# A change to a kernel

A Trainium2 kernel in raw Bass. Each change is traced through the code before it is run; then its result is given, and at the end why.

## The inputs

From the reference program:

~~~python
kernel_name = 'mk_xattn_seq_d1_seqx_r2_da25b8'
~~~

The reference program's inputs, by name, type and shape:

~~~text
x: float32 [4, 2048, 512]
ctx_1024: float32 [4, 77, 512]
mask_BxSxS2_bk1: bool [4, 2048, 77]
L0_xattn_wq: float32 [512, 512]
L0_xattn_wk: float32 [512, 512]
L0_xattn_wv: float32 [512, 512]
L0_xattn_wo: float32 [512, 512]
L0_xattn_gamma: float32 [512]
L0_xattn_beta: float32 [512]
~~~

## The kernel

This version passes the check below. Parts that the changes do not touch are left out, as marked.

~~~python
import numpy as np
import concourse.bass as bass
from concourse import mybir
from contextlib import ExitStack
P = 128
NB, LQ, D, H, HD, LK = 4, 2048, 512, 16, 32, 77
KT = D // P
T = NB * LQ // P
NBLK = T // 4
TB = LQ // P
GW = 4 * LK
NG = 4
HH = H // 2
KM = 64
KR = 16
SCALE = float(np.float32(1.0) / np.sqrt(np.float32(HD)))
EPS = 1e-5
MASKED = -3.0e38
XR = 2
NX = 3
YS = 2
STEPS = [(t, 4, half) for t in range(0, T - 4, 4) for half in range(2)]
STEPS += [(t, 2, half) for t in (T - 4, T - 2) for half in range(2)]
STEP_OF = {(t + r, half): e for e, (t, n, half) in enumerate(STEPS) for r in range(n)}
E = len(STEPS)
FIRST = {t: STEP_OF[t - 4, 0] for t in range(4, T - 4, 4)}
SECOND = {t: STEP_OF[t - 5, 1] for t in range(5, T - 4, 4)}
LAG = 5
LAST = T - 8
VFIN = T - 6
def slot(o):
    return o % 2 if o < LAST else 2 + o - LAST
def consts(o):
    return 3 * o if o < VFIN else 3 * VFIN + 2 * (o - VFIN)
def cross_attention_layernorm(nc, x, xT, ctxT, mask, wq, wk, wv, wo, gamma, beta, out):
    f32, f32r, u8 = mybir.dt.float32, mybir.dt.float32r, mybir.dt.uint8
    ALU = mybir.AluOpType
    ACT = mybir.ActivationFunctionType
    AX = mybir.AxisListType
    x_v = x.rearrange("(t p) d -> t p d", p=P)
    out_v = out.rearrange("(t p) d -> t p d", p=P)
    def w_v(w):
        return w.rearrange("(k p) n -> p k n", p=P)
    ctx = ExitStack()
    with ctx:
        def sb(name, shape, dt=f32):
            return ctx.enter_context(nc.sbuf_tensor(name, shape, dt))
        def sem(name):
            return ctx.enter_context(nc.semaphore(name))
# ... lines 50 to 53 left out
        kh = sb("kh", [P, NG, NB, GW], f32r)
        kl = sb("kl", [P, NG, NB, GW], f32r)
        vm = sb("vm", [P, NB, 2, 4, HD])
        vr = sb("vr", [P, NB, 2, 4, HD])
        msk = sb("msk", [P, 2, TB, LK], u8)
        poison = sb("poison", [P, T])
        pf = sb("pf", [P, 2, TB])
# ... lines 61 to 72 left out
        ptr = sb("ptr", [P, 2, 5, D])
# ... lines 74 to 80 left out
        with ExitStack() as start:
            def early(name, shape):
                return start.enter_context(nc.sbuf_tensor(name, shape, f32))
# ... lines 84 to 92 left out
        ah = sb("ah", [P, NG, D], f32r)
        al = sb("al", [P, NG, D], f32r)
        qh, ql = (qh0, qh1), (ql0, ql1)
        def z_of(o):
            return z[:, o % 2] if o < VFIN else wv_sb[:, o - VFIN] if o < VFIN + KT else xraw[:, o - VFIN - KT]
        def y_of(o):
            return y[:, o % YS] if o < LAST else z_of(o)
        bank = [ctx.enter_context(nc.psum_tensor(f"bank{i}", [P, 512], f32)) for i in range(8)]
        SB, PTB, AVB, MB = bank[0:2], bank[2:4], bank[4:6], bank[6:8]
# ... lines 102 to 110 left out
        p_k, p_v, p_q, p_s, p_tp, p_pv, p_o = (
            sem(n) for n in ("p_k", "p_v", "p_q", "p_s", "p_tp", "p_pv", "p_o"))
        a_w, a_k, a_v, a_xh, a_qh, a_pt, a_exp, a_ah, a_ap = (
            sem(n) for n in ("a_w", "a_k", "a_v", "a_xh", "a_qh", "a_pt", "a_exp", "a_ah", "a_ap"))
        v_z, v_w, v_k, v_pf, v_ps, v_ql, v_st, v_max, v_sum, v_rec, v_al, v_res, v_bs, v_bn, v_y = (
            sem(n) for n in ("v_z", "v_w", "v_k", "v_pf", "v_ps", "v_ql", "v_st", "v_max", "v_sum", "v_rec",
                             "v_al", "v_res", "v_bs", "v_bn", "v_y"))
        g_z, g_vz, g_id, g_xl, g_norm, g_c, g_ap, g_y = (
            sem(n) for n in ("g_z", "g_vz", "g_id", "g_xl", "g_norm", "g_c", "g_ap", "g_y"))
        misc = [("q", i) for i in range(4)]
        for t in range(T):
            o = [("o", t - LAG)] if t >= LAG else []
            q = [("q", t + 4)] if t + 4 < T else []
            misc += q + o if t in SECOND else o + q
        misc += [("o", o) for o in range(T - LAG, T)]
        place = {use: n for n, use in enumerate(misc)}
        def misc_bank(use):
            return MB[place[use] % 2]
        def misc_free(pe, use):
            n = place[use] - 2
            if n < 0:
                return
            kind, i = misc[n]
            reader = {"q": v_ql, "o": v_res}[kind]
            pe.wait_ge(reader, i + 1)
        def av_bank(e, gi):
            return (SB if e == E - 1 else AVB)[gi]
        def columns(e):
            t, n, _ = STEPS[e]
            return slice((t % 4) * P, (t % 4 + n) * P)
        block = ctx.enter_context(nc.Block())
        @block.sync
        def _(sp):
            for k in range(KT):
                sp.dma_start(ctx_sb[:, k, :], ctxT[:, k, :]).then_inc(d_k[k], 16)
                sp.dma_start(wk_sb[:, k, :], w_v(wk)[:, k, :]).then_inc(d_k[k], 16)
            def load_slice(n):
                if n >= NX:
                    sp.wait_ge(g_xl, n - NX + 1)
                sp.dma_start(xraw[:, n % NX, :], xT[n // KT, :, n % KT, :]).then_inc(d_xt[n % NX], 16)
            def load_res(t):
                if t >= XR:
                    sp.wait_ge(v_res, t - XR + 1)
                sp.dma_start(xres[:, t % XR], x_v[t]).then_inc(d_xr[t % XR], 16)
            def load_mask(b):
                if b >= 2:
                    sp.wait_ge(v_st, NG * TB * (b - 1))
                    sp.wait_ge(v_ps, b - 1)
                sp.dma_start(msk[:, b % 2].rearrange("p t k -> p (t k)"),
                             mask[:, b * TB * LK:(b + 1) * TB * LK]).then_inc(d_msk[b % 2], 16)
            def place_v(b0, b1, done):
                bs = slice(b0, b1)
                for e in range(2):
                    sp.dma_start(vm[KM * e:KM * e + KM, bs].rearrange("p b h s d -> p (b h s) d"),
                                 vs[0:KM, bs, :, :, e, :].rearrange("p b h s d -> p (b h s) d")).then_inc(done, 16)
                    for s in range(4):
                        row = KM * e + KR * s
                        sp.dma_start(vr[row + KM + KR - LK:row + KR, bs, :, s, :].rearrange("p b h d -> p (b h) d"),
                                     vs[KM:LK, bs, :, s, e, :].rearrange("p b h d -> p (b h) d")).then_inc(done, 16)
            for k in range(KT):
                sp.dma_start(wq_raw[:, k, :], w_v(wq)[:, k, :]).then_inc(d_wq[k], 16)
                load_slice(k)
            sp.dma_start(wv_sb[:], w_v(wv)).then_inc(d_wv, 16)
            load_mask(0)
            for n in range(4, 8):
                load_slice(n)
            sp.dma_start(wo_raw[:], w_v(wo)).then_inc(d_wo, 16)
            for t in range(XR):
                load_res(t)
            sp.dma_start(gam[:], gamma.partition_broadcast(P)).then_inc(d_gb, 16)
            sp.dma_start(bet[:], beta.partition_broadcast(P)).then_inc(d_gb, 16)
            load_mask(1)
            for n in range(8, 10):
                load_slice(n)
            for t in range(T + 3):
                if t + 10 < 4 * NBLK:
                    load_slice(t + 10)
                if t == 1:
                    sp.wait_ge(g_vz, 1)
                    sp.wait_ge(a_v, 1)
                    place_v(0, 1, d_vm[0])
                if t == 3:
                    sp.wait_ge(a_v, NB)
                    place_v(1, NB, d_vm[1])
                if t in (TB + 1, 2 * TB + 1):
                    load_mask(t // TB + 1)
                o = t - LAG - 2
                if 0 <= o < LAST:
                    sp.wait_ge(g_y, o + 1)
                    sp.dma_start(out_v[o], y_of(o)).then_inc(d_y[o % YS], 16)
                if 0 <= t - LAG < T - XR:
                    load_res(t - LAG + XR)
# ... lines 203 to 212 left out
        def _(pe):
# ... lines 214 to 220 left out
            def project_v(b):
                if b == 0:
                    pe.wait_ge(d_wv, 16)
                if b >= 2:
                    pe.wait_ge(a_v, b - 1)
                for k in range(KT):
                    last = nc.tensor.matmul(AVB[b % 2][0:LK, :], ctx_sb[:, k, b * LK:(b + 1) * LK], wv_sb[:, k, :],
                                            start=(k == 0), stop=(k == KT - 1))
                last.then_inc(p_v, 1)
            def project_q(i):
                blk, m = i // 4, i % 4
                misc_free(pe, ("q", i))
                if i >= 4:
                    pe.wait_ge(g_xl, 4 * (blk + 1))
                o = misc_bank(("q", i))
                n = 0
                for k in range(KT):
                    if i == 0:
                        pe.wait_ge(v_w, k + 1)
                        pe.wait_ge(g_xl, k + 1)
                    for w, s in ((wqh, xh), (wqh, xl), (wql, xh)):
                        last = nc.tensor.matmul(o[:], w[:, k, m * P:(m + 1) * P], s[:, blk % 2, k, :],
                                                start=(n == 0), stop=(n == 3 * KT - 1))
                        n += 1
                last.then_inc(p_q, 1)
            def scores(t, groups):
                blk, r = t // 4, t % 4
                for g in groups:
                    i = NG * t + g
                    if t == 0:
                        pe.wait_ge(v_k, 4 * g + 4)
                    pe.wait_ge(v_ql, 4 * blk + g + 1)
                    if i >= 2:
                        pe.wait_ge(v_st, i - 1)
                    o = SB[i % 2][:, 0:GW]
                    for n, (w, s) in enumerate(((qh, kh), (qh, kl), (ql, kh))):
                        last = nc.tensor.matmul(o, w[blk % 2][:, g, r * P:(r + 1) * P], s[:, g, t // TB, :],
                                                start=(n == 0), stop=(n == 2))
                    last.then_inc(p_s, 1)
            def transpose_p(t, half):
                n = 2 * t + half
                pe.wait_ge(g_norm, n + 1)
                if n >= 1:
                    pe.wait_ge(a_pt, n)
                for s in range(4):
                    last = nc.tensor.transpose(PTB[0][:, s * P:(s + 1) * P], pn[:, half, s, :], ident[:])
                last.then_inc(p_tp, 1)
                nc.tensor.transpose(PTB[1][:, 0:P], pn[:, half, 4, :], ident[:]).then_inc(p_tp, 1)
            def weigh_v(e):
                t, n, half = STEPS[e]
                b, cols = t // TB, columns(e)
                if e == 0:
                    pe.wait_ge(d_vm[0], 160)
                    pe.wait_ge(d_vm[1], 160)
                pe.wait_ge(a_pt, 2 * (t + n - 1) + half + 1)
                if e == 0:
                    pe.wait_ge(a_v, NB)
                elif e < E - 1:
                    pe.wait_ge(v_al, 2 * e)
                else:
                    pe.wait_ge(v_st, NG * T)
                for v, first in ((vm, True), (vr, False)):
                    for j in range(4):
                        for gi in range(2):
                            rows = slice(KM * gi, KM * gi + KM)
                            c = j if first else 4
                            mm = nc.tensor.matmul(av_bank(e, gi)[HD * j:HD * (j + 1), 0:n * P], v[rows, b, half, j, :],
                                                  ptr[rows, half, c, cols], start=first, stop=not first)
                            if not first and j == 3:
                                mm.then_inc(p_pv, 1)
            def project_o(t):
                r = t % 4
                misc_free(pe, ("o", t))
                o = misc_bank(("o", t))
                n = 0
                for k in range(KT):
                    pe.wait_ge(v_al, 2 * STEP_OF[t, k // 2] + k % 2 + 1)
                    for w, s in ((ah, woh), (ah, wol), (al, woh)):
                        last = nc.tensor.matmul(o[:], w[:, k, r * P:(r + 1) * P], s[:, k, :],
                                                start=(n == 0), stop=(n == 3 * KT - 1))
                        n += 1
                last.then_inc(p_o, 1)
            for i in range(4):
                project_q(i)
            for t in range(T - 4):
                scores(t, (0, 1))
                if t == 0:
                    project_v(0)
                if t == 1:
                    pe.wait_ge(g_id, 2)
                if t in SECOND:
                    project_q(t + 4)
                    weigh_v(SECOND[t])
                elif t >= LAG:
                    project_o(t - LAG)
                if t >= 1:
                    transpose_p(t - 1, 0)
                scores(t, (2, 3))
                if t < 3:
                    project_v(t + 1)
                if t in SECOND:
                    if t == LAG:
                        pe.wait_ge(a_w, KT + 1)
                        pe.wait_ge(v_w, KT + 1)
                    project_o(t - LAG)
                else:
                    project_q(t + 4)
                if t in FIRST:
                    weigh_v(FIRST[t])
                if t >= 1:
                    transpose_p(t - 1, 1)
            scores(T - 4, (0, 1))
            project_o(T - 9)
            transpose_p(T - 5, 0)
            scores(T - 4, (2, 3))
            weigh_v(E - 6)
            transpose_p(T - 5, 1)
            scores(T - 3, (0, 1))
            transpose_p(T - 4, 0)
            weigh_v(E - 5)
            scores(T - 3, (2, 3))
            project_o(T - 8)
            transpose_p(T - 4, 1)
            project_o(T - 7)
            scores(T - 2, (0, 1))
            transpose_p(T - 3, 0)
            scores(T - 2, (2, 3))
            project_o(T - 6)
            transpose_p(T - 3, 1)
            scores(T - 1, (0, 1))
            weigh_v(E - 4)
            transpose_p(T - 2, 0)
            scores(T - 1, (2, 3))
            weigh_v(E - 3)
            project_o(T - 5)
            transpose_p(T - 2, 1)
            transpose_p(T - 1, 0)
            project_o(T - 4)
            transpose_p(T - 1, 1)
            weigh_v(E - 2)
            project_o(T - 3)
            weigh_v(E - 1)
            project_o(T - 2)
            project_o(T - 1)
        @block.scalar
        def _(act):
            def keep(dst, src):
                return nc.scalar.activation(dst, src, ACT.Copy)
            def keep_x(n):
                act.wait_ge(d_xt[n % NX], 16 * (n // NX + 1))
                if n // KT >= 2:
                    act.wait_ge(p_q, 4 * (n // KT - 1))
                keep(xh[:, n // KT % 2, n % KT, :], xraw[:, n % NX, :]).then_inc(a_xh, 1)
            def keep_q(i):
                blk, m = i // 4, i % 4
                act.wait_ge(p_q, i + 1)
                if i == 4:
                    act.wait_ge(v_w, KT)
                if blk >= 2:
                    act.wait_ge(p_s, 4 * NG * (blk - 1))
                keep(qh[blk % 2][:, m, :], misc_bank(("q", i))[:]).then_inc(a_qh, 1)
            def keep_pt(t, half):
                n = 2 * t + half
                cols = slice((t % 4) * P, (t % 4 + 1) * P)
                act.wait_ge(p_tp, 2 * n + 1)
                if t >= 4:
                    act.wait_ge(p_pv, 2 * STEP_OF[t // 4 * 4 - 4, half] + 2)
                keep(ptr[:, half, 0:4, cols], PTB[0][:].rearrange("p (c q) -> p c q", c=4))
                act.wait_ge(p_tp, 2 * n + 2)
                keep(ptr[:, half, 4, cols], PTB[1][:, 0:P]).then_inc(a_pt, 1)
            def exps(t, half):
                act.wait_ge(v_max, 2 * t + half + 1)
                for h in range(HH * half, HH * half + HH):
                    s = pr[:, h, :]
                    last = nc.scalar.activation(s, s, ACT.Exp, bias=nm[:, t % 2, h:h + 1], scale=1.0)
                last.then_inc(a_exp, 1)
            def keep_a(e):
                t, n, half = STEPS[e]
                for gi in range(2):
                    act.wait_ge(p_pv, 2 * e + gi + 1)
                    if t >= 4:
                        act.wait_ge(p_o, t + n - 4)
                    keep(ah[:, 2 * half + gi, columns(e)], av_bank(e, gi)[:, 0:n * P]).then_inc(a_ah, 1)
            def standardise(o):
                e = slot(o)
                act.wait_ge(g_c, consts(o) + 3)
                if YS <= o < LAST:
                    act.wait_ge(d_y[o % YS], 16 * (o // YS))
                nc.scalar.activation(y_of(o), z_of(o), ACT.Identity, bias=rs[:, e, 2:3],
                                     scale=rs[:, e, 1:2]).then_inc(a_ap, 1)
            def keep_k(g):
                act.wait_ge(p_k, g + 1)
                for j in range(4):
                    rows = slice(32 * j, 32 * j + 32)
                    nc.scalar.activation(kh[rows, g, :, j * LK:(j + 1) * LK],
                                         bank[g][rows, 0:NB * LK].rearrange("p (b k) -> p b k", b=NB), ACT.Copy,
                                         scale=SCALE).then_inc(a_k, 1)
            def keep_v(b):
                act.wait_ge(p_v, b + 1)
                keep(vs[0:LK, b].rearrange("p h s e d -> p (h s e d)"), AVB[b % 2][0:LK, :]).then_inc(a_v, 1)
            for k in range(KT):
                act.wait_ge(d_wq[k], 16)
                keep(wqh[:, k, :], wq_raw[:, k, :]).then_inc(a_w, 1)
                keep_x(k)
            act.wait_ge(v_z, 1)
            keep_k(0)
            keep_k(1)
# ... lines 428 to 435 left out
            keep_q(3)
            act.wait_ge(d_wo, 16)
            keep(woh[:], wo_raw[:]).then_inc(a_w, 1)
            for t in range(T - 4):
                if t >= 1 and t - 1 not in SECOND:
                    keep_q(t + 3)
                if t - 1 in FIRST:
                    keep_a(FIRST[t - 1])
                if t >= 2:
                    keep_pt(t - 2, 1)
                if t + 8 < 4 * NBLK:
# ... lines 447 to 449 left out
                exps(t, 0)
                if t < 3:
                    keep_v(t)
                if t in SECOND:
                    keep_q(t + 4)
                    keep_a(SECOND[t])
                if t >= 1:
                    keep_pt(t - 1, 0)
                if t == 2:
                    keep_v(3)
                exps(t, 1)
            keep_q(T - 1)
            keep_pt(T - 6, 1)
            standardise(T - 10)
            exps(T - 4, 0)
            keep_pt(T - 5, 0)
            exps(T - 4, 1)
            keep_a(E - 6)
            keep_pt(T - 5, 1)
            standardise(T - 9)
            exps(T - 3, 0)
            keep_pt(T - 4, 0)
            keep_a(E - 5)
            exps(T - 3, 1)
            keep_pt(T - 4, 1)
            standardise(T - 8)
            exps(T - 2, 0)
            keep_pt(T - 3, 0)
            exps(T - 2, 1)
            standardise(T - 7)
            keep_pt(T - 3, 1)
            exps(T - 1, 0)
            keep_a(E - 4)
            keep_pt(T - 2, 0)
            exps(T - 1, 1)
            keep_a(E - 3)
            keep_pt(T - 2, 1)
            keep_pt(T - 1, 0)
            keep_pt(T - 1, 1)
            keep_a(E - 2)
            keep_a(E - 1)
        @block.vector
        def _(dve):
            nc.vector.memset(kh[:].bitcast(f32), 0.0).then_inc(v_z, 1)
            def low_k(g):
                for j in range(4):
                    rows = slice(32 * j, 32 * j + 32)
                    dve.wait_ge(a_k, 4 * g + j + 1)
                    nc.vector.scalar_tensor_tensor(
                        out=kl[rows, g, :, j * LK:(j + 1) * LK],
                        in0=bank[g][rows, 0:NB * LK].rearrange("p (b k) -> p b k", b=NB), scalar=SCALE,
                        in1=kh[rows, g, :, j * LK:(j + 1) * LK].bitcast(f32), op0=ALU.mult,
                        op1=ALU.subtract).then_inc(v_k, 1)
            def mask_all(b):
                ts = slice(b * TB, (b + 1) * TB)
                nc.vector.tensor_reduce(pf[:, 0], msk[:, b % 2], AX.X, ALU.min).then_inc(v_pf, 1)
                dve.wait_ge(v_pf, 2 * b + 1)
                nc.vector.tensor_scalar(pf[:, 1], pf[:, 0], MASKED, 10.0, ALU.mult, ALU.mult).then_inc(v_pf, 1)
                dve.wait_ge(v_pf, 2 * b + 2)
                nc.vector.tensor_tensor(poison[:, ts], pf[:, 1], pf[:, 1], ALU.subtract).then_inc(v_ps, 1)
            def low_q(i):
                blk, m = i // 4, i % 4
                dve.wait_ge(a_qh, i + 1)
                nc.vector.tensor_tensor(ql[blk % 2][:, m, :], misc_bank(("q", i))[:],
                                        qh[blk % 2][:, m, :].bitcast(f32), ALU.subtract).then_inc(v_ql, 1)
            def mask_max(t, half):
                b = t // TB
                if half == 0:
                    dve.wait_ge(d_msk[b % 2], 16 * (b // 2 + 1))
                if t >= 1:
                    dve.wait_ge(g_norm, 2 * (t - 1) + half + 1)
                for g in (2 * half, 2 * half + 1):
                    i = NG * t + g
                    dve.wait_ge(p_s, i + 1)
                    nc.vector.scalar_tensor_tensor(
                        out=pr[:, 4 * g:4 * g + 4, :],
                        in0=msk[:, b % 2, t % TB, :].unsqueeze(1).broadcast_to([P, 4, LK]), scalar=MASKED,
                        in1=SB[i % 2][:, 0:GW].rearrange("p (h k) -> p h k", h=4),
                        op0=ALU.mult, op1=ALU.add).then_inc(v_st, 1)
                dve.wait_ge(v_st, NG * t + 2 * half + 2)
                nc.vector.tensor_reduce(nm[:, t % 2, HH * half:HH * half + HH], pr[:, HH * half:HH * half + HH, :],
                                        AX.X, ALU.max, negate=True).then_inc(v_max, 1)
            def row_sums(t, half):
                hs = slice(HH * half, HH * half + HH)
                n = 2 * t + half + 1
                dve.wait_ge(a_exp, n)
                nc.vector.tensor_reduce(sm[:, t % 2, hs], pr[:, hs, :], AX.X, ALU.add).then_inc(v_sum, 1)
                dve.wait_ge(v_sum, n)
                nc.vector.reciprocal(rec[:, t % 2, hs], sm[:, t % 2, hs]).then_inc(v_rec, 1)
            def low_a(e):
                t, n, half = STEPS[e]
                for gi in range(2):
                    g, cols = 2 * half + gi, columns(e)
                    dve.wait_ge(a_ah, 2 * e + gi + 1)
                    nc.vector.tensor_tensor(al[:, g, cols], av_bank(e, gi)[:, 0:n * P], ah[:, g, cols].bitcast(f32),
                                            ALU.subtract).then_inc(v_al, 1)
            def residual(o):
                e = slot(o)
                dve.wait_ge(p_o, o + 1)
                dve.wait_ge(d_xr[o % XR], 16 * (o // XR + 1))
                if 2 <= o < VFIN:
                    dve.wait_ge(a_ap, o - 1)
                nc.vector.tensor_tensor(z_of(o), misc_bank(("o", o))[:], xres[:, o % XR, :],
                                        ALU.add).then_inc(v_res, 1)
                dve.wait_ge(v_res, o + 1)
                nc.vector.bn_stats(st[:, e], z_of(o)).then_inc(v_bs, 1)
                dve.wait_ge(v_bs, o + 1)
                nc.vector.bn_aggr(mv[:, e], st[:, e]).then_inc(v_bn, 1)
            def finish_1(o):
                dve.wait_ge(v_bn, o + 1)
                nc.vector.scalar_tensor_tensor(out=y_of(o), in0=z_of(o), scalar=mv[:, slot(o), 0:1], in1=gam[:],
                                               op0=ALU.subtract, op1=ALU.mult).then_inc(v_y, 1)
            def finish_2(o):
                dve.wait_ge(v_y, 2 * (o - VFIN) + 1)
                dve.wait_ge(g_c, consts(o) + 2)
                nc.vector.scalar_tensor_tensor(out=y_of(o), in0=y_of(o), scalar=rs[:, slot(o), 1:2], in1=bet[:],
                                               op0=ALU.mult, op1=ALU.add).then_inc(v_y, 1)
            for k in range(KT):
                dve.wait_ge(a_w, k + 1)
                nc.vector.tensor_tensor(wql[:, k, :], wq_raw[:, k, :], wqh[:, k, :].bitcast(f32),
                                        ALU.subtract).then_inc(v_w, 1)
            dve.wait_ge(g_z, 1)
            low_k(0)
            low_k(1)
# ... lines 574 to 579 left out
            for t in range(T - 4):
                if t >= 1:
                    row_sums(t - 1, 1)
                if t in SECOND:
                    low_a(FIRST[t - 1])
                mask_max(t, 0)
                if t == 0:
                    dve.wait_ge(a_w, KT + 1)
                    nc.vector.tensor_tensor(wol[:], wo_raw[:], woh[:].bitcast(f32), ALU.subtract).then_inc(v_w, 1)
                if t >= 1 and t - 1 not in SECOND:
                    low_q(t + 3)
                if t in SECOND:
                    low_q(t + 4)
                    low_a(SECOND[t])
                mask_max(t, 1)
                row_sums(t, 0)
                if t >= LAG:
                    residual(t - LAG)
                if t % TB == 2:
                    mask_all(t // TB)
            row_sums(T - 5, 1)
            mask_max(T - 4, 0)
            low_q(T - 1)
            mask_max(T - 4, 1)
            row_sums(T - 4, 0)
            residual(T - 9)
            row_sums(T - 4, 1)
            low_a(E - 6)
            mask_max(T - 3, 0)
            low_a(E - 5)
            mask_max(T - 3, 1)
            row_sums(T - 3, 0)
            residual(T - 8)
            row_sums(T - 3, 1)
            mask_max(T - 2, 0)
            residual(T - 7)
            mask_max(T - 2, 1)
            row_sums(T - 2, 0)
            residual(T - 6)
            row_sums(T - 2, 1)
            mask_max(T - 1, 0)
            low_a(E - 4)
            mask_max(T - 1, 1)
            row_sums(T - 1, 0)
            low_a(E - 3)
            row_sums(T - 1, 1)
            finish_1(T - 6)
            finish_2(T - 6)
            residual(T - 5)
            finish_1(T - 5)
            residual(T - 4)
            finish_2(T - 5)
            finish_1(T - 4)
            low_a(E - 2)
            finish_2(T - 4)
            low_a(E - 1)
            residual(T - 3)
            finish_1(T - 3)
            finish_2(T - 3)
# ... lines 639 to 645 left out
        def _(pool):
# ... lines 647 to 650 left out
            nc.gpsimd.affine_select(out=ident[:], in_=ident[:], compare_op=ALU.not_equal, fill=1.0, base=0,
                                    pattern=[[-1, P]], channel_multiplier=1).then_inc(g_id, 1)
            nc.gpsimd.memset(vr[:], 0.0).then_inc(g_vz, 1)
            def low_x(n):
                pool.wait_ge(a_xh, n + 1)
                if n // KT >= 2:
                    pool.wait_ge(p_q, 4 * (n // KT - 1))
                nc.gpsimd.tensor_tensor(xl[:, n // KT % 2, n % KT, :], xraw[:, n % NX, :],
                                        xh[:, n // KT % 2, n % KT, :].bitcast(f32), ALU.subtract).then_inc(g_xl, 1)
            def normalise(t, half):
                hs = slice(HH * half, HH * half + HH)
                pool.wait_ge(v_rec, 2 * t + half + 1)
                if t >= 1:
                    pool.wait_ge(p_tp, 2 * (2 * (t - 1) + half) + 2)
                nc.gpsimd.tensor_tensor(pn[:, half, 0:4, :].rearrange("p s (e k) -> p (s e) k", e=2), pr[:, hs, 0:KM],
                                        rec[:, t % 2, hs].unsqueeze(2).broadcast_to([P, HH, KM]), ALU.mult)
                nc.gpsimd.tensor_tensor(pn[:, half, 4, :].rearrange("p (e s k) -> p s e k", e=2, s=4),
                                        pr[:, hs, LK - KR:LK].rearrange("p (s e) k -> p s e k", e=2),
                                        rec[:, t % 2, hs].rearrange("p (s e) -> p s e", e=2).unsqueeze(3)
                                        .broadcast_to([P, 4, 2, KR]), ALU.mult).then_inc(g_norm, 1)
            def deviation(o):
                e = slot(o)
                pool.wait_ge(v_ps, o // TB + 1)
                pool.wait_ge(v_bn, o + 1)
                if 2 <= o < LAST:
                    pool.wait_ge(a_ap, o - 1)
                nc.gpsimd.tensor_scalar(rs[:, e, 0:1], mv[:, e, 1:2], EPS, poison[:, o:o + 1], ALU.add,
                                        ALU.add).then_inc(g_c, 1)
                pool.wait_ge(g_c, consts(o) + 1)
                nc.gpsimd.tensor_tensor(rs[:, e, 1:2], rs[:, e, 0:1], mhalf[:], ALU.pow).then_inc(g_c, 1)
                if o < VFIN:
                    pool.wait_ge(g_c, consts(o) + 2)
                    nc.gpsimd.tensor_scalar(rs[:, e, 2:3], mv[:, e, 0:1], -1.0, rs[:, e, 1:2], ALU.mult,
                                            ALU.mult).then_inc(g_c, 1)
            def gain_and_shift(o):
                pool.wait_ge(a_ap, o + 1)
                nc.gpsimd.tensor_tensor(y_of(o), y_of(o), gam[:], ALU.mult).then_inc(g_ap, 1)
                pool.wait_ge(g_ap, o + 1)
                nc.gpsimd.tensor_tensor(y_of(o), y_of(o), bet[:], ALU.add).then_inc(g_y, 1)
# ... lines 690 to 700 left out
                if t + 8 < 4 * NBLK:
                    low_x(t + 8)
                normalise(t, 0)
            deviation(T - 10)
            normalise(T - 5, 1)
            gain_and_shift(T - 11)
            normalise(T - 4, 0)
            deviation(T - 9)
            normalise(T - 4, 1)
            gain_and_shift(T - 10)
            normalise(T - 3, 0)
            deviation(T - 8)
            normalise(T - 3, 1)
            gain_and_shift(T - 9)
            deviation(T - 7)
            normalise(T - 2, 0)
            deviation(T - 6)
            normalise(T - 2, 1)
            normalise(T - 1, 0)
            normalise(T - 1, 1)
            gain_and_shift(T - 8)
            deviation(T - 5)
            deviation(T - 4)
            gain_and_shift(T - 7)
            deviation(T - 3)
            deviation(T - 2)
            deviation(T - 1)
def kernel(x, ctx_1024, mask_BxSxS2_bk1, L0_xattn_wq, L0_xattn_wk, L0_xattn_wv, L0_xattn_wo,
# ... lines 729 to 731 left out
    nc = bacc.Bacc("TRN2", target_bir_lowering=False, num_devices=1, dynamic_dma_scratch_size=1024)
    c = np.ascontiguousarray
    x2 = np.asarray(x).reshape(NB * LQ, D)
    arrays = {
        "x": c(x2),
        "xT": c(x2.reshape(NBLK, 512, KT, P).transpose(0, 3, 2, 1)),
        "ctxT": c(np.asarray(ctx_1024).reshape(NB * LK, KT, P).transpose(2, 1, 0)),
        "mask": c(np.asarray(mask_BxSxS2_bk1).reshape(T, P, LK).transpose(1, 0, 2).reshape(P, T * LK)),
        "wq": c(L0_xattn_wq), "wk": c(L0_xattn_wk), "wv": c(L0_xattn_wv), "wo": c(np.asarray(L0_xattn_wo).reshape(2, 4, 2, HD, D).transpose(0, 2, 1, 3, 4).reshape(D, D)),
        "gamma": c(L0_xattn_gamma), "beta": c(L0_xattn_beta),
    }
    args = [nc.dram_tensor(n, a.shape, mybir.dt.from_np(a.dtype), kind="ExternalInput").ap() for n, a in arrays.items()]
    out = nc.dram_tensor("out", [NB * LQ, D], mybir.dt.float32, kind="ExternalOutput").ap()
# ... lines 745 to 748 left out
~~~

## The check

Each version is built for the chip and then run in the instruction-level simulator with its race detector on. The run must end, and the outputs must be finite and agree with the reference within bounds. A version can fail by a data race, a semaphore race, a deadlock, NaN or inf, wrong values, a read of memory that it has not written, or a refusal by the build. The simulator fills memory that was never written with NaN and refuses most reads of bytes that still belong to an earlier tile.

## Change 1, to the kernel above

~~~diff
--- before.py
+++ after.py
@@ -19,13 +19,12 @@
 XR = 2
 NX = 3
 YS = 2
-STEPS = [(t, 4, half) for t in range(0, T - 4, 4) for half in range(2)]
-STEPS += [(t, 2, half) for t in (T - 4, T - 2) for half in range(2)]
-STEP_OF = {(t + r, half): e for e, (t, n, half) in enumerate(STEPS) for r in range(n)}
+STEPS = [(t, 4) for t in range(0, T - 4, 4)] + [(T - 4, 2), (T - 2, 2)]
+STEP_OF = {t + r: e for e, (t, n) in enumerate(STEPS) for r in range(n)}
 E = len(STEPS)
-FIRST = {t: STEP_OF[t - 4, 0] for t in range(4, T - 4, 4)}
-SECOND = {t: STEP_OF[t - 5, 1] for t in range(5, T - 4, 4)}
-LAG = 5
+PARTS = [(1, 0), (1, 1), (0, 0), (0, 1)]
+VALUES = {t: STEP_OF[t - 5] for t in range(5, T - 4, 4)}
+LAG = 6
 LAST = T - 8
 VFIN = T - 6
 def slot(o):
@@ -54,7 +53,7 @@
         kh = sb("kh", [P, NG, NB, GW], f32r)
         kl = sb("kl", [P, NG, NB, GW], f32r)
         vm = sb("vm", [P, NB, 2, 4, HD])
-        vr = sb("vr", [P, NB, 2, 4, HD])
+        vr = sb("vr", [P, NB, 2, 2, HD])
         msk = sb("msk", [P, 2, TB, LK], u8)
         poison = sb("poison", [P, T])
         pf = sb("pf", [P, 2, TB])
@@ -118,11 +117,12 @@
         g_z, g_vz, g_id, g_xl, g_norm, g_c, g_ap, g_y = (
             sem(n) for n in ("g_z", "g_vz", "g_id", "g_xl", "g_norm", "g_c", "g_ap", "g_y"))
         misc = [("q", i) for i in range(4)]
-        for t in range(T):
-            o = [("o", t - LAG)] if t >= LAG else []
-            q = [("q", t + 4)] if t + 4 < T else []
-            misc += q + o if t in SECOND else o + q
-        misc += [("o", o) for o in range(T - LAG, T)]
+        for t in range(T - 4):
+            misc += [("o", t - LAG)] if t >= LAG else []
+            misc += [("v", VALUES[t])] if t in VALUES else []
+            misc += [("q", t + 4)]
+        misc += [("o", T - 10), ("o", T - 9), ("v", E - 3), ("o", T - 8), ("o", T - 7), ("o", T - 6), ("o", T - 5),
+                 ("v", E - 2), ("o", T - 4), ("v", E - 1), ("o", T - 3), ("o", T - 2), ("o", T - 1)]
         place = {use: n for n, use in enumerate(misc)}
         def misc_bank(use):
             return MB[place[use] % 2]
@@ -131,12 +131,16 @@
             if n < 0:
                 return
             kind, i = misc[n]
-            reader = {"q": v_ql, "o": v_res}[kind]
-            pe.wait_ge(reader, i + 1)
-        def av_bank(e, gi):
-            return (SB if e == E - 1 else AVB)[gi]
+            if kind == "q":
+                pe.wait_ge(v_ql, i + 1)
+            elif kind == "o":
+                pe.wait_ge(v_res, i + 1)
+            else:
+                pe.wait_ge(v_al, 4 * i + 2)
+        def av_bank(e, part):
+            return {(1, 0): PTB[1], (1, 1): misc_bank(("v", e)), (0, 0): AVB[0], (0, 1): AVB[1]}[part]
         def columns(e):
-            t, n, _ = STEPS[e]
+            t, n = STEPS[e]
             return slice((t % 4) * P, (t % 4 + n) * P)
         block = ctx.enter_context(nc.Block())
         @block.sync
@@ -165,7 +169,7 @@
                                  vs[0:KM, bs, :, :, e, :].rearrange("p b h s d -> p (b h s) d")).then_inc(done, 16)
                     for s in range(4):
                         row = KM * e + KR * s
-                        sp.dma_start(vr[row + KM + KR - LK:row + KR, bs, :, s, :].rearrange("p b h d -> p (b h) d"),
+                        sp.dma_start(vr[row + KM + KR - LK:row + KR, bs, :, s % 2, :].rearrange("p b h d -> p (b h) d"),
                                      vs[KM:LK, bs, :, s, e, :].rearrange("p b h d -> p (b h) d")).then_inc(done, 16)
             for k in range(KT):
                 sp.dma_start(wq_raw[:, k, :], w_v(wq)[:, k, :]).then_inc(d_wq[k], 16)
@@ -257,7 +261,7 @@
                         last = nc.tensor.matmul(o, w[blk % 2][:, g, r * P:(r + 1) * P], s[:, g, t // TB, :],
                                                 start=(n == 0), stop=(n == 2))
                     last.then_inc(p_s, 1)
-            def transpose_p(t, half):
+            def transpose_p(t, half, after=None):
                 n = 2 * t + half
                 pe.wait_ge(g_norm, n + 1)
                 if n >= 1:
@@ -265,36 +269,45 @@
                 for s in range(4):
                     last = nc.tensor.transpose(PTB[0][:, s * P:(s + 1) * P], pn[:, half, s, :], ident[:])
                 last.then_inc(p_tp, 1)
+                if after is not None:
+                    pe.wait_ge(v_al, 4 * after + 1)
                 nc.tensor.transpose(PTB[1][:, 0:P], pn[:, half, 4, :], ident[:]).then_inc(p_tp, 1)
             def weigh_v(e):
-                t, n, half = STEPS[e]
+                t, n = STEPS[e]
                 b, cols = t // TB, columns(e)
+                misc_free(pe, ("v", e))
                 if e == 0:
                     pe.wait_ge(d_vm[0], 160)
                     pe.wait_ge(d_vm[1], 160)
-                pe.wait_ge(a_pt, 2 * (t + n - 1) + half + 1)
-                if e == 0:
                     pe.wait_ge(a_v, NB)
-                elif e < E - 1:
-                    pe.wait_ge(v_al, 2 * e)
                 else:
-                    pe.wait_ge(v_st, NG * T)
-                for v, first in ((vm, True), (vr, False)):
-                    for j in range(4):
+                    pe.wait_ge(v_al, 4 * e)
+                for half in range(2):
+                    pe.wait_ge(a_pt, 2 * (t + n - 1) + half + 1)
+                    for s in range(4):
+                        j = (s + 2 * half) % 4
                         for gi in range(2):
                             rows = slice(KM * gi, KM * gi + KM)
-                            c = j if first else 4
-                            mm = nc.tensor.matmul(av_bank(e, gi)[HD * j:HD * (j + 1), 0:n * P], v[rows, b, half, j, :],
-                                                  ptr[rows, half, c, cols], start=first, stop=not first)
-                            if not first and j == 3:
-                                mm.then_inc(p_pv, 1)
+                            nc.tensor.matmul(av_bank(e, (half, gi))[HD * j:HD * (j + 1), 0:n * P], vm[rows, b, half, s, :],
+                                             ptr[rows, half, s, cols], start=True, stop=False)
+                for half, gi in PARTS:
+                    for a in range(2):
+                        rows, j = slice(KM * gi + HD * a, KM * gi + HD * (a + 1)), (a + half) % 2
+                        mm = nc.tensor.matmul(av_bank(e, (half, gi))[2 * HD * j:2 * HD * (j + 1), 0:n * P],
+                                              vr[rows, b, half, :, :].rearrange("p s d -> p (s d)"),
+                                              ptr[rows, half, 4, cols], start=False, stop=True)
+                    mm.then_inc(p_pv, 1)
             def project_o(t):
                 r = t % 4
                 misc_free(pe, ("o", t))
                 o = misc_bank(("o", t))
                 n = 0
-                for k in range(KT):
-                    pe.wait_ge(v_al, 2 * STEP_OF[t, k // 2] + k % 2 + 1)
+                if t == 0:
+                    pe.wait_ge(a_w, KT + 1)
+                    pe.wait_ge(v_w, KT + 1)
+                for i, (half, gi) in enumerate(PARTS):
+                    k = 2 * half + gi
+                    pe.wait_ge(v_al, 4 * STEP_OF[t] + i + 1)
                     for w, s in ((ah, woh), (ah, wol), (al, woh)):
                         last = nc.tensor.matmul(o[:], w[:, k, r * P:(r + 1) * P], s[:, k, :],
                                                 start=(n == 0), stop=(n == 3 * KT - 1))
@@ -308,58 +321,50 @@
                     project_v(0)
                 if t == 1:
                     pe.wait_ge(g_id, 2)
-                if t in SECOND:
-                    project_q(t + 4)
-                    weigh_v(SECOND[t])
-                elif t >= LAG:
+                if t >= LAG:
                     project_o(t - LAG)
-                if t >= 1:
-                    transpose_p(t - 1, 0)
-                scores(t, (2, 3))
+                if t in VALUES:
+                    weigh_v(VALUES[t])
+                    scores(t, (2, 3))
+                    transpose_p(t - 1, 0, after=VALUES[t])
+                else:
+                    if t >= 1:
+                        transpose_p(t - 1, 0)
+                    scores(t, (2, 3))
                 if t < 3:
                     project_v(t + 1)
-                if t in SECOND:
-                    if t == LAG:
-                        pe.wait_ge(a_w, KT + 1)
-                        pe.wait_ge(v_w, KT + 1)
-                    project_o(t - LAG)
-                else:
-                    project_q(t + 4)
-                if t in FIRST:
-                    weigh_v(FIRST[t])
+                project_q(t + 4)
                 if t >= 1:
                     transpose_p(t - 1, 1)
             scores(T - 4, (0, 1))
-            project_o(T - 9)
+            project_o(T - 10)
             transpose_p(T - 5, 0)
             scores(T - 4, (2, 3))
-            weigh_v(E - 6)
+            project_o(T - 9)
             transpose_p(T - 5, 1)
             scores(T - 3, (0, 1))
-            transpose_p(T - 4, 0)
-            weigh_v(E - 5)
+            weigh_v(E - 3)
             scores(T - 3, (2, 3))
+            transpose_p(T - 4, 0, after=E - 3)
             project_o(T - 8)
             transpose_p(T - 4, 1)
+            scores(T - 2, (0, 1))
             project_o(T - 7)
-            scores(T - 2, (0, 1))
             transpose_p(T - 3, 0)
             scores(T - 2, (2, 3))
             project_o(T - 6)
             transpose_p(T - 3, 1)
             scores(T - 1, (0, 1))
-            weigh_v(E - 4)
-            transpose_p(T - 2, 0)
+            project_o(T - 5)
+            weigh_v(E - 2)
             scores(T - 1, (2, 3))
-            weigh_v(E - 3)
-            project_o(T - 5)
+            transpose_p(T - 2, 0, after=E - 2)
             transpose_p(T - 2, 1)
             transpose_p(T - 1, 0)
             project_o(T - 4)
             transpose_p(T - 1, 1)
-            weigh_v(E - 2)
+            weigh_v(E - 1)
             project_o(T - 3)
-            weigh_v(E - 1)
             project_o(T - 2)
             project_o(T - 1)
         @block.scalar
@@ -384,7 +389,7 @@
                 cols = slice((t % 4) * P, (t % 4 + 1) * P)
                 act.wait_ge(p_tp, 2 * n + 1)
                 if t >= 4:
-                    act.wait_ge(p_pv, 2 * STEP_OF[t // 4 * 4 - 4, half] + 2)
+                    act.wait_ge(p_pv, 4 * STEP_OF[t // 4 * 4 - 4] + 4)
                 keep(ptr[:, half, 0:4, cols], PTB[0][:].rearrange("p (c q) -> p c q", c=4))
                 act.wait_ge(p_tp, 2 * n + 2)
                 keep(ptr[:, half, 4, cols], PTB[1][:, 0:P]).then_inc(a_pt, 1)
@@ -395,12 +400,12 @@
                     last = nc.scalar.activation(s, s, ACT.Exp, bias=nm[:, t % 2, h:h + 1], scale=1.0)
                 last.then_inc(a_exp, 1)
             def keep_a(e):
-                t, n, half = STEPS[e]
-                for gi in range(2):
-                    act.wait_ge(p_pv, 2 * e + gi + 1)
+                t, n = STEPS[e]
+                for i, part in enumerate(PARTS):
+                    act.wait_ge(p_pv, 4 * e + i + 1)
                     if t >= 4:
                         act.wait_ge(p_o, t + n - 4)
-                    keep(ah[:, 2 * half + gi, columns(e)], av_bank(e, gi)[:, 0:n * P]).then_inc(a_ah, 1)
+                    keep(ah[:, 2 * part[0] + part[1], columns(e)], av_bank(e, part)[:, 0:n * P]).then_inc(a_ah, 1)
             def standardise(o):
                 e = slot(o)
                 act.wait_ge(g_c, consts(o) + 3)
@@ -437,10 +442,8 @@
             act.wait_ge(d_wo, 16)
             keep(woh[:], wo_raw[:]).then_inc(a_w, 1)
             for t in range(T - 4):
-                if t >= 1 and t - 1 not in SECOND:
+                if t >= 1:
                     keep_q(t + 3)
-                if t - 1 in FIRST:
-                    keep_a(FIRST[t - 1])
                 if t >= 2:
                     keep_pt(t - 2, 1)
                 if t + 8 < 4 * NBLK:
@@ -450,9 +453,8 @@
                 exps(t, 0)
                 if t < 3:
                     keep_v(t)
-                if t in SECOND:
-                    keep_q(t + 4)
-                    keep_a(SECOND[t])
+                if t in VALUES:
+                    keep_a(VALUES[t])
                 if t >= 1:
                     keep_pt(t - 1, 0)
                 if t == 2:
@@ -460,33 +462,31 @@
                 exps(t, 1)
             keep_q(T - 1)
             keep_pt(T - 6, 1)
-            standardise(T - 10)
+            standardise(T - 11)
             exps(T - 4, 0)
             keep_pt(T - 5, 0)
             exps(T - 4, 1)
-            keep_a(E - 6)
             keep_pt(T - 5, 1)
+            standardise(T - 10)
+            exps(T - 3, 0)
+            keep_a(E - 3)
+            keep_pt(T - 4, 0)
+            exps(T - 3, 1)
             standardise(T - 9)
-            exps(T - 3, 0)
-            keep_pt(T - 4, 0)
-            keep_a(E - 5)
-            exps(T - 3, 1)
             keep_pt(T - 4, 1)
-            standardise(T - 8)
             exps(T - 2, 0)
             keep_pt(T - 3, 0)
             exps(T - 2, 1)
-            standardise(T - 7)
+            standardise(T - 8)
             keep_pt(T - 3, 1)
             exps(T - 1, 0)
-            keep_a(E - 4)
+            keep_a(E - 2)
+            exps(T - 1, 1)
             keep_pt(T - 2, 0)
-            exps(T - 1, 1)
-            keep_a(E - 3)
+            standardise(T - 7)
             keep_pt(T - 2, 1)
             keep_pt(T - 1, 0)
             keep_pt(T - 1, 1)
-            keep_a(E - 2)
             keep_a(E - 1)
         @block.vector
         def _(dve):
@@ -536,13 +536,13 @@
                 nc.vector.tensor_reduce(sm[:, t % 2, hs], pr[:, hs, :], AX.X, ALU.add).then_inc(v_sum, 1)
                 dve.wait_ge(v_sum, n)
                 nc.vector.reciprocal(rec[:, t % 2, hs], sm[:, t % 2, hs]).then_inc(v_rec, 1)
-            def low_a(e):
-                t, n, half = STEPS[e]
-                for gi in range(2):
-                    g, cols = 2 * half + gi, columns(e)
-                    dve.wait_ge(a_ah, 2 * e + gi + 1)
-                    nc.vector.tensor_tensor(al[:, g, cols], av_bank(e, gi)[:, 0:n * P], ah[:, g, cols].bitcast(f32),
-                                            ALU.subtract).then_inc(v_al, 1)
+            def low_a(e, parts):
+                n, cols = STEPS[e][1], columns(e)
+                for i in parts:
+                    g = 2 * PARTS[i][0] + PARTS[i][1]
+                    dve.wait_ge(a_ah, 4 * e + i + 1)
+                    nc.vector.tensor_tensor(al[:, g, cols], av_bank(e, PARTS[i])[:, 0:n * P],
+                                            ah[:, g, cols].bitcast(f32), ALU.subtract).then_inc(v_al, 1)
             def residual(o):
                 e = slot(o)
                 dve.wait_ge(p_o, o + 1)
@@ -580,20 +580,21 @@
             for t in range(T - 4):
                 if t >= 1:
                     row_sums(t - 1, 1)
-                if t in SECOND:
-                    low_a(FIRST[t - 1])
                 mask_max(t, 0)
                 if t == 0:
                     dve.wait_ge(a_w, KT + 1)
                     nc.vector.tensor_tensor(wol[:], wo_raw[:], woh[:].bitcast(f32), ALU.subtract).then_inc(v_w, 1)
-                if t >= 1 and t - 1 not in SECOND:
+                if t >= 1:
                     low_q(t + 3)
-                if t in SECOND:
-                    low_q(t + 4)
-                    low_a(SECOND[t])
+                if t in VALUES:
+                    if t >= LAG:
+                        residual(t - LAG)
+                    low_a(VALUES[t], (0, 1))
                 mask_max(t, 1)
                 row_sums(t, 0)
-                if t >= LAG:
+                if t in VALUES:
+                    low_a(VALUES[t], (2, 3))
+                elif t >= LAG:
                     residual(t - LAG)
                 if t % TB == 2:
                     mask_all(t // TB)
@@ -602,37 +603,36 @@
             low_q(T - 1)
             mask_max(T - 4, 1)
             row_sums(T - 4, 0)
+            residual(T - 10)
             residual(T - 9)
             row_sums(T - 4, 1)
-            low_a(E - 6)
             mask_max(T - 3, 0)
-            low_a(E - 5)
+            low_a(E - 3, (0, 1))
             mask_max(T - 3, 1)
+            low_a(E - 3, (2, 3))
             row_sums(T - 3, 0)
+            row_sums(T - 3, 1)
             residual(T - 8)
-            row_sums(T - 3, 1)
             mask_max(T - 2, 0)
+            mask_max(T - 2, 1)
             residual(T - 7)
-            mask_max(T - 2, 1)
             row_sums(T - 2, 0)
+            row_sums(T - 2, 1)
             residual(T - 6)
-            row_sums(T - 2, 1)
             mask_max(T - 1, 0)
-            low_a(E - 4)
+            residual(T - 5)
+            low_a(E - 2, (0, 1, 2, 3))
             mask_max(T - 1, 1)
             row_sums(T - 1, 0)
-            low_a(E - 3)
             row_sums(T - 1, 1)
             finish_1(T - 6)
             finish_2(T - 6)
-            residual(T - 5)
             finish_1(T - 5)
+            finish_2(T - 5)
             residual(T - 4)
-            finish_2(T - 5)
             finish_1(T - 4)
-            low_a(E - 2)
+            low_a(E - 1, (0, 1, 2, 3))
             finish_2(T - 4)
-            low_a(E - 1)
             residual(T - 3)
             finish_1(T - 3)
             finish_2(T - 3)
@@ -701,25 +701,27 @@
                 if t + 8 < 4 * NBLK:
                     low_x(t + 8)
                 normalise(t, 0)
+            deviation(T - 11)
+            normalise(T - 5, 1)
+            gain_and_shift(T - 12)
+            normalise(T - 4, 0)
             deviation(T - 10)
-            normalise(T - 5, 1)
+            normalise(T - 4, 1)
             gain_and_shift(T - 11)
-            normalise(T - 4, 0)
             deviation(T - 9)
-            normalise(T - 4, 1)
+            normalise(T - 3, 0)
             gain_and_shift(T - 10)
-            normalise(T - 3, 0)
+            normalise(T - 3, 1)
             deviation(T - 8)
-            normalise(T - 3, 1)
+            normalise(T - 2, 0)
             gain_and_shift(T - 9)
+            normalise(T - 2, 1)
             deviation(T - 7)
-            normalise(T - 2, 0)
             deviation(T - 6)
-            normalise(T - 2, 1)
             normalise(T - 1, 0)
+            deviation(T - 5)
             normalise(T - 1, 1)
             gain_and_shift(T - 8)
-            deviation(T - 5)
             deviation(T - 4)
             gain_and_shift(T - 7)
             deviation(T - 3)
@@ -732,12 +734,14 @@
     nc = bacc.Bacc("TRN2", target_bir_lowering=False, num_devices=1, dynamic_dma_scratch_size=1024)
     c = np.ascontiguousarray
     x2 = np.asarray(x).reshape(NB * LQ, D)
+    wo4 = np.asarray(L0_xattn_wo).reshape(2, 4, 2, HD, D).transpose(0, 2, 1, 3, 4)
+    wo4 = np.stack([wo4[0], np.roll(wo4[1], 2, axis=1)])
     arrays = {
         "x": c(x2),
         "xT": c(x2.reshape(NBLK, 512, KT, P).transpose(0, 3, 2, 1)),
         "ctxT": c(np.asarray(ctx_1024).reshape(NB * LK, KT, P).transpose(2, 1, 0)),
         "mask": c(np.asarray(mask_BxSxS2_bk1).reshape(T, P, LK).transpose(1, 0, 2).reshape(P, T * LK)),
-        "wq": c(L0_xattn_wq), "wk": c(L0_xattn_wk), "wv": c(L0_xattn_wv), "wo": c(np.asarray(L0_xattn_wo).reshape(2, 4, 2, HD, D).transpose(0, 2, 1, 3, 4).reshape(D, D)),
+        "wq": c(L0_xattn_wq), "wk": c(L0_xattn_wk), "wv": c(L0_xattn_wv), "wo": c(wo4.reshape(D, D)),
         "gamma": c(L0_xattn_gamma), "beta": c(L0_xattn_beta),
     }
     args = [nc.dram_tensor(n, a.shape, mybir.dt.from_np(a.dtype), kind="ExternalInput").ap() for n, a in arrays.items()]
~~~

### Trace

1. Hunks in order.
- Constants: `STEPS` becomes 17 entries covering both halves, with `STEP_OF` keyed by tile; `PARTS` and `VALUES` are new; `LAG` goes 5 to 6.
- `vr` shrinks to [P, NB, 2, 2, HD].
- `misc` and `misc_free`: a "v" use joins "q" and "o"; `av_bank` spans PTB[1], a misc bank, AVB[0] and AVB[1].
- `place_v`: slot `s % 2`.
- PE: `transpose_p(after=)`, new `weigh_v`, `project_o` in PARTS order, loop and tail reordered.
- ACT: `keep_pt` and `keep_a` thresholds, loop and tail. DVE: `low_a(e, parts)`, loop and tail. Pool: tail shifted by one tile. Host: `wo4` rolled.

2. Constants: T = 4*2048/128 = 64. STEPS holds tiles 0, 4, ..., 56 (e = 0..14), then (60,2) as e = 15 and (62,2) as e = 16, so E = 17. `VALUES` has t = 5, 9, ..., 57 with e = 0..13; the tail issues E-3 = 14, 15 and 16. Every step runs once.

3. Does the packed `vr` give the right product? `row = KM*e + KR*s` puts s in 32-row group a = s//2, at row offset 16*(s%2), with data only in slot s%2 and zeros from the Pool memset elsewhere. So `vr[rows, b, half]` with 32 rows by 64 columns is block diagonal. The output pair `(a + half) % 2` covers j = 2a+2half mod 4 and the next, matching `j = (s + 2 * half) % 4`. The slice `[2*HD*j : 2*HD*(j+1)]` starts at 0 or 64. Host `np.roll(wo4[1], 2, axis=1)` rolls the s axis of [e, s, HD, D], so row block s moves to s+2. The values agree.

4. Do the PSUM flags hold? Each `start=True` matmul clears only the bank and the one 32-partition quadrant it writes, since M = 32. The four j cover four quadrants once per bank. The `start=False` matmuls then add on set bits in quadrants 0-1 or 2-3. The two a tiles of one bank are different row tiles, but they write disjoint quadrants; the Trainium skill (PSUM) reports the measured error for different row tiles in one bank × quadrant, while its quoted guide is stricter, about the whole bank. A small doubt remains here.

5. PTB[1] is now shared. At t = 5, `weigh_v(0)` waits `a_pt` 7 for half 0 and 8 for half 1. Transposes n = 0..7 were issued before it, so `a_pt` 8 means PTB[1] has been read. Then n = 8 waits `v_al >= 1`, which is part (1,0) read by both ACT (`a_ah` 1) and DVE. Middle e = 7 (t = 33): `a_pt` 64, last issued n = 63. E-3 waits 120, E-2 waits 124, E-1 waits 128; each is the last transpose issued. Closed.

6. Misc banks. Places: q0..q8 are 0..8, v0 is 9, q9 is 10, o0 is 11. PE at t = 5 runs weigh_v(0), then project_q(9); at t = 9 project_o(3), weigh_v(1), project_q(13), as listed. v0 waits `v_ql` 8, q9 waits `v_ql` 9, o0 waits `v_al` 2. The tail list o54, o55, v14, o56..o59, v15, o60, v16, o61..o63 equals the PE order. AVB reuse waits `v_al 4*e`. No hole.

7. `ah`/`al` reuse: e = 1 waits `p_o` 4, and project_o(3) precedes weigh_v(1). E-3 waits 56, E-2 waits 58, E-1 waits 60; PE has issued o up to 55, 59 and 60 before these. `ptr` reuse waits `p_pv 4*STEP_OF[...] + 4`: tiles 4..7 wait 4, tiles 60..63 wait 60. Both hold.

8. Does the t = 5 round cycle? DVE: mask_max(5,0), low_q(8), low_a parts 0 and 1, mask_max(5,1), row_sums(5,0), low_a parts 2 and 3. ACT: keep_q(8), keep_pt(3,1), exps(5,0), keep_a(0), keep_pt(4,0). PE: weigh_v(0), scores(5,(2,3)), transpose n = 8. `keep_a` needs only weigh_v, and transpose n = 8 needs only `v_al` 1. It advances. In the tail, weigh_v(E-3) waits `v_res` 55, given by residual(T-10), whose inputs are already issued. It advances too.

9. Among the readers of the changed `LAG` that the diff leaves alone are those in the SP program: `for t in range(T + 3)`, with `o = t - LAG - 2` and `if 0 <= t - LAG < T - XR: load_res(t - LAG + XR)`. The stores need o up to 55, which is t = 63; inside the range. The pool tail begins at T-11 (`deviation`) and T-12 (`gain_and_shift`) and the ACT tail at T-11 (`standardise`), one tile earlier than before, as a shift of LAG by one would need; their loop lines are left out.

10. Run the residual loads. The start loads tiles 0 and 1. At t = 6, load_res(2). The loop's last t is 66, so t - LAG = 60 and the last call is load_res(62). The guard would allow 61, which needs t = 67, outside `range(T + 3)`. With LAG = 5 the last trip gave 61 and load_res(63). So tile 63's residual load has no issuer in the printed lines.

11. What waits for it? `residual(o)` has `dve.wait_ge(d_xr[o % XR], 16 * (o // XR + 1))`. For o = 63 that is d_xr[1] >= 512. Slot 1 gets loads for 1, 3, ..., 61: 31 loads, 496. The printed DVE lines end at finish_2(T-3); the residuals for T-2 and T-1 lie in left-out lines 639 to 645, but tile 63 needs its residual for the output, and PE issues `project_o(T - 1)`. Left-out SP lines 203 to 212 are unchanged; a second load of tile 63 there would have been redundant in the passing code, whose loop already issued it.

12. Could something else raise d_xr[1]? The printed increments are only in load_res. DVE therefore stops at 496 of 512, v_bn never reaches 64, Pool's deviation(T-1) waits for ever, and the last store cannot be made.

13. Ranking: the missing sixty-fourth residual load is met on every schedule and leaves a wait short by 16. The row-tile doubt of step 4 is only possible. The forecast is a hang at the end of the run, at residual(63).

Verdict before the run: it deadlocks (chance of passing: 4 in 100).

### Result

The version deadlocked.

~~~text
DeadlockException: Deadlock detected!
simulate(): machine quiescent with 11 timeline(s) still parked — deadlock:
  Core 0: DVE is stuck at I-10068 (TensorTensor, kernel.py:552): d_xr1 (Sem119) is 496 and must be >= 512. Everything found on this core that adds to it has run; SP I-457 (DMACopy, kernel.py:158) is the last in program order.
  Core 0: ACT is stuck at I-11511 (EventSemaphore, just after kernel.py:373): barrier_Pool_Activation_PE_DVE_SP_release (Sem97) is 0 and must be >= 1. PL I-11520 (EventSemaphore) would add 4, but comes 5 instructions after I-11502, where PL is stuck.
  Core 0: SP is stuck at I-475 (DMACopy, kernel.py:212): v_y (Sem153) is 10 and must be >= 12. DVE I-10074 (TensorScalarPtr, kernel.py:560) would add 1, but comes 3 instructions after I-10068, where DVE is stuck; 1 more instruction would add to it.
  Core 0: PL is stuck at I-11502 (TensorScalarPtr, kernel.py:677): v_bn (Sem152) is 63 and must be >= 64. DVE I-10072 (BNStatsAggregate, kernel.py:557
~~~

## Why change 1 failed

Another version passed the same check. Against the failing version:

~~~diff
--- before.py
+++ after.py
@@ -186,7 +186,7 @@
             load_mask(1)
             for n in range(8, 10):
                 load_slice(n)
-            for t in range(T + 3):
+            for t in range(T + LAG):
                 if t + 10 < 4 * NBLK:
                     load_slice(t + 10)
                 if t == 1:
~~~

The rule comes from the code: `range(T + 3)` must reach the last trip on which `load_res(t - LAG + XR)` is due. The guard `0 <= t - LAG < T - XR` admits t - LAG up to 61, so `LAG = 6` needs t = 67. The range ends at t = 66, whose call is load_res(62), and tile 63 is never loaded. With LAG = 5, t = 66 gave load_res(63), so the bound fitted exactly in the passing kernel.

Slot 1 then receives tiles 1, 3, ..., 61: 31 loads, or 31 × 16 = 496. `residual` for tile 63 waits `16 * (o // XR + 1)` = 512. The message prints d_xr1 at 496 with 512 needed and says that everything that adds to it has run. DVE stops there. Pool waits for v_bn 64 at 63, SP waits for v_y 12 at 10, and ACT is at the closing barrier; all three follow from DVE's stop.

The repair's `range(T + LAG)` runs to t = 69. Trip 67 issues load_res(63), and the guards skip the remaining work. That is a cure, since the data itself now arrives. A chip would be harmed too (not run): no instruction supplies the missing 16, and the Trainium skill on debugging hangs lists unsatisfiable semaphore waits as a cause.

The trace in hindsight. The forecast was right. Steps 10 and 11 decided it; 496, 512 and v_bn at 63 match the message.

One side step is false. Step 8: "transpose n = 8 needs only `v_al` 1". `transpose_p(4, 0, after=0)` also waits `g_norm` 9 and `a_pt` 8. The conclusion that the round advances stands, since the run reached tile 63.

Step 11's reading of left-out lines 203 to 212 was an inference from redundancy, and step 12 relied on printed increments only; the message confirms both, for nothing further adds to d_xr1. Step 9 left the Pool loop lines open; Pool reached v_bn 63.

Step 4's row-tile doubt stands in the passing version too. Passing the simulator does not settle it for a chip.

To carry over. When a pipeline lag constant grows, recompute the last trip of every loop that subtracts it, including loops the diff leaves alone with a literal bound such as `T + 3`, and count the final loads against the last wait.
